# Transformer layer: self-attention, cross-attention, then routed expert feed-forward

A Trainium2 kernel in raw Bass, and a series of changes to it. Each change is traced through the code, then its result is given.

The attention phase walks 32 blocks of four 128-token tiles, 16 for self-attention and 16 for cross-attention, with one step per tile and block `b + 1` prepared while block `b` is attended. The vector engine normalises rows into the single buffer `xn`; the tensor engine transposes and projects them through `front_ps`; the scalar and vector engines copy the results into `q_bd`, `k_sb` and the two `v_bd` buffers. The softmax then passes through `score_ps`, `logit`, `probT_ps` and `probT`, `values` multiplies by `v_bd`, and `residual` adds the output to `x_all`. Each compute engine runs its own program through `schedule`, and counting semaphores such as `s_ln`, `s_xT`, `s_ve`, `s_pTe` and `s_pv`, raised on the last instruction of each stage, order the engines. The router and expert phases follow in functions of their own.

## The inputs

The reference program's inputs, by name, type and shape:

~~~text
x: float32 [128, 64, 128]
ctx_1024: float32 [128, 64, 128]
mask_Bx1xSxS2_bf1: bool [128, 1, 64, 64]
L0_attn_Wq: float32 [128, 128]
L0_attn_bq: float32 [128]
L0_attn_Wk: float32 [128, 128]
L0_attn_bk: float32 [128]
L0_attn_Wv: float32 [128, 128]
L0_attn_bv: float32 [128]
L0_attn_Wo: float32 [128, 128]
L0_attn_bo: float32 [128]
L0_xattn_Wsym: float32 [1, 64]
L0_xattn_Wq: float32 [192, 128]
L0_xattn_bq: float32 [128]
L0_xattn_Wk: float32 [192, 128]
L0_xattn_bk: float32 [128]
L0_xattn_Wv: float32 [192, 128]
L0_xattn_bv: float32 [128]
L0_xattn_Wo: float32 [128, 128]
L0_xattn_bo: float32 [128]
L0_xattn_distance_scale: float32 [1]
L0_xattn_parity_strength: float32 [1]
L0_xattn_localization_length: float32 [1]
L0_ffn_Wg: float32 [128, 8]
L0_ffn_W1: float32 [8, 128, 256]
L0_ffn_W2: float32 [8, 256, 128]
~~~

## The kernel

This version passes the check below. Parts that the changes do not touch are left out, as marked.

~~~python
from contextlib import ExitStack
import concourse.bass as bass
from concourse import mybir
from concourse.alu_op_type import AluOpType as ALU
ACT = mybir.ActivationFunctionType
F32 = mybir.dt.float32
BF16 = mybir.dt.bfloat16
I32 = mybir.dt.int32
U32 = mybir.dt.uint32
U8 = mybir.dt.uint8
AX = mybir.AxisListType
P = 128
BATCH, SEQ, D = 128, 64, 128
HEADS = 16
HD = D // HEADS
TOKENS = BATCH * SEQ
TILES = TOKENS // P
BLOCK = 4
BLOCKS = TILES // BLOCK
EXPERTS = 8
FF = 256
CAP = TOKENS // EXPERTS
SYM = 64
EPS = 1e-5
NEG = -(2.0 ** 100)
R_NORM, R_TOKEN, R_GATE, REC = D, 2 * D, 2 * D + 1, 2 * D + 2
ROUND = 8
ROUTED = -(-(TILES + EXPERTS - 1) // 8) * 8
C_IDENT = 0
C_HEAD = C_IDENT + P
C_DECAY = C_HEAD + 4
C_DIST = C_DECAY + SEQ
C_PARITY = C_DIST + SEQ
C_SAME = C_PARITY + SEQ
C_BEFORE = C_SAME + P
C_LOWER = C_BEFORE + P
C_ONES = C_LOWER + P
C_IOTA = C_ONES + P
C_REST = C_IOTA + P
C_RUN = C_REST + EXPERTS * TILES
C_TOKEN = C_RUN + EXPERTS * TILES
C_BITS = C_TOKEN + TILES
DIGITS = 15
C_PACK = C_BITS + 3 * (DIGITS + 1)
C_COLS = C_PACK + ROUTED
def constants():
# ... lines 47 to 61 left out
    c[:, C_REST:C_RUN] = np.tile(EXPERTS - np.arange(EXPERTS), TILES)[None, :]
    c[:, C_RUN:C_TOKEN] = np.tile(np.arange(TILES) > 0, EXPERTS)[None, :]
# ... lines 64 to 71 left out
NAMES = ["q", "k", "v", "o"]
def after(engine, semaphore, value):
    if isinstance(value, int) and value <= 0:
        return
    engine.wait_ge(semaphore, value)
def passed(engine, semaphore):
    engine.sem_inc(semaphore, 1)
def build(nc, a, stop_after=3):
    ctx = ExitStack()
    with ctx:
        def sb(name, shape, dt=F32):
            return ctx.enter_context(nc.sbuf_tensor(name, shape, dt))
        def sem(name):
            return ctx.enter_context(nc.semaphore(name))
# ... lines 86 to 97 left out
def attention(nc, a, x_all, cst, w1, w2, s_we, empty):
    ctx = ExitStack()
    with ctx:
        def sb(name, shape, dt=F32):
            return ctx.enter_context(nc.sbuf_tensor(name, shape, dt))
        def pb(name, shape):
            return ctx.enter_context(nc.psum_tensor(name, shape, F32))
        def sem(name):
            return ctx.enter_context(nc.semaphore(name))
# ... lines 107 to 139 left out
        k_bd = [sb(f"k_bd{i}", [P, 2, BLOCK, 4, SEQ]) for i in range(2)]
        v_bd = [sb(f"v_bd{i}", [P, 2 * BLOCK, 8, 2, HD + 1]) for i in range(2)]
        logit = [sb(f"logit{i}", [P, HEADS, SEQ]) for i in range(4)]
        top = [sb(f"top{i}", [P, HEADS]) for i in range(4)]
        probT = [sb(f"probT{i}", [P, 8, P]) for i in range(2)]
        o_sb = sb("o_sb", [P, 8, 2, HD])
        oT = sb("oT", [P, P])
        rden = sb("rden", [P, 8, 2])
        score_ps = [pb(f"score_ps{i}", [P, HEADS, SEQ]) for i in range(2)]
        probT_ps = pb("probT_ps", [P, 8, P])
        front_ps = pb("front_ps", [P, BLOCK, P])
        out_ps = pb("out_ps", [P, 512])
        o_ps = out_ps[:, 0:288].rearrange("p (m s h e) -> p m s h e", m=8, s=2, h=2)
# ... lines 153 to 170 left out
        s_xba = sem("s_xba")
        s_vz = sem("s_vz")
        s_mhalf = sem("s_mhalf")
        s_ctx = [sem(f"s_ctx{i}") for i in range(2)]
        s_mask = [sem(f"s_mask{i}") for i in range(2)]
        s_bn = sem("s_bn")
        s_stat = sem("s_stat")
        s_veps = sem("s_veps")
        s_rstd = sem("s_rstd")
        s_ln = sem("s_ln")
        s_xT = sem("s_xT")
        s_xTe = sem("s_xTe")
        s_cT = sem("s_cT")
        s_cTe = sem("s_cTe")
        s_q = sem("s_q")
        s_qe = sem("s_qe")
        s_k = sem("s_k")
        s_ke = sem("s_ke")
        s_v = sem("s_v")
        s_ve = sem("s_ve")
        s_va = sem("s_va")
        s_kbd = sem("s_kbd")
        s_mf = sem("s_mf")
        s_mb = sem("s_mb")
        s_score = sem("s_score")
        s_logit = sem("s_logit")
        s_top = sem("s_top")
        s_sub = sem("s_sub")
        s_prob = sem("s_prob")
        s_pT = sem("s_pT")
        s_pTe = sem("s_pTe")
        s_pv = sem("s_pv")
        s_rden = sem("s_rden")
        s_norm = sem("s_norm")
        s_oT = sem("s_oT")
        s_oTe = sem("s_oTe")
# ... lines 207 to 217 left out
        X_CHUNKS = [(0, 1), (1, 2), (2, 4), (4, BLOCKS)]
        N_SMALL = 5
        PAIRS = 2 * TILES
        HALF = 2
        ITERS = 2 * BLOCKS // HALF
        MID = ITERS // 2
        def schedule(engine, body, step):
            body(0, 0, 0, True)
            with engine.Fori(1, MID - 1) as it:
                body(it * HALF, 0, 0, False)
            body((MID - 1) * HALF, 0, 1, False)
            body(MID * HALF, 1, 1, False)
            with engine.Fori(MID + 1, ITERS - 1) as it:
                body(it * HALF, 1, 1, False)
            body((ITERS - 1) * HALF, 1, None, False)
        def spread_values(par, s, h):
            src = front_ps[64 * s:64 * s + 64].rearrange("p t (m h e) -> p t m h e", m=8, h=2)[:, :, :, h, :]
            dst = v_bd[par][64 * h:64 * h + 64].rearrange("p (t s) m h e -> p t s m h e", s=2)
            return dst[:, :, s, :, h, 0:HD], src
        def steps(block0, att, nxt, first):
            for u in range(HALF * BLOCK):
                h = u // BLOCK
                ahead = att if h == 0 else nxt
                yield block0 * BLOCK + u, u, block0 + h, h, u % BLOCK, att, ahead
        block = ctx.enter_context(nc.Block())
        @block.sync
        def _(sp):
            def load_x(i):
                b0, b1 = X_CHUNKS[i]
                sp.dma_start(x_all[:, b0 * BLOCK:b1 * BLOCK, :], x_dram[:, b0 * BLOCK:b1 * BLOCK, :]).then_inc(s_x[i], 16)
            load_x(0)
            sp.dma_start(cst[:, 0:C_SAME], a["cst"][:, 0:C_SAME]).then_inc(s_cst, 16)
            sp.dma_start(tab[:, 0, :], a["biases"]).then_inc(s_small, 16)
            sp.dma_start(rows32[:, :], a["rows"]).then_inc(s_small, 16)
# ... lines 252 to 270 left out
            def load(c, par):
                after(sp, s_cT, c - 1)
                sp.dma_start(ctx_in[par][:, :, :], ctx_dram[:, bass.ds(c * BLOCK, BLOCK), :]).then_inc(s_ctx[par], 16)
                after(sp, s_mf, c - 1)
                passed(sp, s_passed_s)
                sp.dma_start(mask_in[par][:, :, :], mask_dram[:, bass.ds(c * BLOCK, BLOCK), :]).then_inc(s_mask[par], 16)
            for c in range(2):
                load(c, c)
            with sp.Fori(1, BLOCKS // 2) as i:
                for par in range(2):
                    load(i * 2 + par, par)
# ... lines 282 to 288 left out
            sp.wait_ge(s_slots, 16)
            if "x3" in a:
                sp.wait_ge(s_res, 2 * TILES)
                sp.dma_start(a["x3"].rearrange("(t p) d -> p t d", p=P), x_all[:, :, :]).then_inc(s_st, 16)
                sp.wait_ge(s_st, 16)
        @block.tensor
        def _(pe):
            pe.wait_ge(s_cst, 16)
            pe.wait_ge(s_symz, 1 + 3)
            for i in range(3):
                mm = pe.matmul(out_ps[0:8, 0:D], sym_at[:, i, :], w_sym[:, i, :], start=(i == 0), stop=(i == 2))
            mm.then_inc(s_symps, 1)
            def transpose_x(b):
                pe.wait_ge(s_ln, b + 1)
                after(pe, s_ve, b)
                after(pe, s_va, b)
                for t in range(BLOCK):
                    mm = pe.transpose(front_ps[:, t, :], xn[:, t, :], ident)
                mm.then_inc(s_xT, 1)
            def transpose_ctx(b, par):
                c = b - BLOCKS
                pe.wait_ge(s_ctx[par], (c - par) * 8 + 16)
                pe.wait_ge(s_xTe, b + 1)
                for t in range(BLOCK):
                    mm = pe.transpose(front_ps[:, t, :], ctx_in[par][:, t, :], ident)
                mm.then_inc(s_cT, 1)
            def project(t, src, signal):
                out = front_ps[:, :, :].rearrange("p t c -> p (t c)")
                att, i = t // 2, t % 2
                pe.matmul(out, bt[:, 4 * att + i, :], rows[:, :], start=True, stop=False)
                pe.matmul(out, w_in[:, att, i, :], src[:, :, :, :].rearrange("d t s q -> d (t s q)"),
                          start=False, stop=True).then_inc(signal, 1)
            def project_q(b, att):
                pe.wait_ge(s_xTe, b + 1)
                if att:
                    pe.wait_ge(s_cTe, b - BLOCKS + 1)
                project(2 * att, xT, s_q)
            def project_k(b, att):
                pe.wait_ge(s_qe, b + 1)
                project(2 * att + 1, cT if att else xT, s_k)
            def project_v(b, att):
                src = cT if att else xT
                pe.wait_ge(s_ke, b + 1)
                pe.matmul(front_ps[:, :, :], rows[:, 0:P], bt[:, 4 * att + 2, :].unsqueeze(1).to_broadcast([6, BLOCK, D]),
                          start=True, stop=False, skip_group_check=True)
                for t in range(BLOCK):
                    mm = pe.matmul(front_ps[:, t, :], src[:, t, :, :].rearrange("d s q -> d (s q)"), w_v[:, att, :],
                                   start=False, stop=(t == BLOCK - 1), skip_group_check=True)
                mm.then_inc(s_v, 1)
            def front(b, par, att, slot):
                if att is None:
                    return
                if slot == 0:
                    transpose_x(b)
                elif slot == 1 and att:
                    transpose_ctx(b, par)
                elif slot == 2:
                    project_q(b, att)
                elif slot == 4:
                    project_k(b, att)
                elif slot == 6:
                    project_v(b, att)
            def scores(n, u, b, par, t, g):
# ... lines 352 to 357 left out
                                   q_bd[par][64 * j:64 * j + 64, g, t, :, :], k_bd[par][64 * j:64 * j + 64, g, t, :, :],
                                   start=True, stop=True)
                if g == 1:
                    mm.then_inc(s_score, 1)
            def transpose_probs(n, u):
                pe.wait_ge(s_prob, n + 1)
                for half in range(2):
                    after(pe, s_pTe, 2 * n - 1 + half)
                    for m in range(4 * half, 4 * half + 4):
                        mm = pe.transpose(probT_ps[:, m, :], logit[u % 4][:, 2 * m:2 * m + 2, :], ident)
                    mm.then_inc(s_pT, 1)
            def values(n, u, b):
                par, t = u // BLOCK, u % BLOCK
                after(pe, s_res, n)
                pe.wait_ge(s_ve, b + 1)
                pe.wait_ge(s_va, b + 1)
                for m in range(8):
                    if m % 4 == 0:
                        pe.wait_ge(s_pTe, 2 * n + 1 + m // 4)
                    mm = pe.matmul(o_ps[:, m], probT[u % 2][:, m, :], v_bd[par][:, 2 * t:2 * t + 2, m],
                                   start=True, stop=True)
                mm.then_inc(s_pv, 1)
            def transpose_out(n):
                pe.wait_ge(s_norm, n + 1)
                pe.transpose(oT_ps, o_sb[:, :, :, :].rearrange("p m h e -> p (m h e)"), ident).then_inc(s_oT, 1)
            def project_out(n, att):
                pe.wait_ge(s_oTe, n + 1)
                pe.matmul(y_ps, oT[:, :], w_o[:, att, :], start=True, stop=True).then_inc(s_y, 1)
            for slot in range(2 * BLOCK):
                if slot == 2:
                    pe.wait_ge(s_w[0], 16)
                    pe.wait_ge(s_bt, 16 * 6)
                    pe.wait_ge(s_rows, 1)
                front(0, 0, 0, slot)
            pe.wait_ge(s_w[1], 16)
            def body(block0, att, nxt, first):
                for n, u, b, par, t, here, ahead in steps(block0, att, nxt, first):
                    if not (first and u < 2):
                        transpose_probs(n - 2, (u - 2) % 8)
                    scores(n, u, b, par, t, 0)
                    if not (first and u < 3):
                        transpose_out(n - 3)
                    scores(n, u, b, par, t, 1)
                    if not (first and u < 3):
                        late = 0 if (att == 1 and isinstance(block0, int) and block0 == BLOCKS and u < 3) else att
                        project_out(n - 3, late)
                    front(b + 1, 1 - par, ahead, 2 * t)
                    if not (first and u < 2):
                        values(n - 2, (u - 2) % 8, b if t >= 2 else b - 1)
                    front(b + 1, 1 - par, ahead, 2 * t + 1)
            schedule(pe, body, None)
            n = PAIRS
            transpose_probs(n - 2, 6)
            transpose_out(n - 3)
            project_out(n - 3, 1)
            values(n - 2, 6, 2 * BLOCKS - 1)
            transpose_probs(n - 1, 7)
            transpose_out(n - 2)
            project_out(n - 2, 1)
            values(n - 1, 7, 2 * BLOCKS - 1)
            transpose_out(n - 1)
            project_out(n - 1, 1)
        @block.scalar
        def _(act):
# ... lines 422 to 425 left out
            def evacuate_x(b):
                after(act, s_xT, b + 1)
                act.activation(xT[:, :, :, :].rearrange("p t s q -> p t (s q)"), front_ps[:, :, :],
                               ACT.Copy).then_inc(s_xTe, 1)
            def evacuate_ctx(b):
                act.wait_ge(s_cT, b - BLOCKS + 1)
                act.activation(cT[:, :, :, :].rearrange("p t s q -> p t (s q)"), front_ps[:, :, :],
                               ACT.Copy).then_inc(s_cTe, 1)
            def quarters():
                for j in range(2):
                    for g in range(2):
                        for s in range(2):
                            yield g, s, slice(64 * j + 32 * g, 64 * j + 32 * g + 32), slice(64 * j + 32 * s,
                                                                                            64 * j + 32 * s + 32)
            def evacuate_q(b, par):
                act.wait_ge(s_q, b + 1)
                after(act, s_score, (b - 1) * BLOCK)
                for g, s, src, dst in quarters():
                    ins = act.activation(q_bd[par][dst, g, :, s, :], front_ps[src, :, 64 * s:64 * s + 64],
                                         ACT.Copy, scale=HD ** -0.5)
                ins.then_inc(s_qe, 1)
            def evacuate_k(b):
                act.wait_ge(s_k, b + 1)
                after(act, s_kbd, b)
                for g, s, src, dst in quarters():
                    ins = act.activation(k_sb[dst, g, :, :], front_ps[src, :, 64 * s:64 * s + 64], ACT.Copy)
                ins.then_inc(s_ke, 1)
            def front(b, par, att, slot):
                if att is None:
                    return
                if slot == 0:
                    evacuate_x(b)
                elif slot == 1 and att:
                    evacuate_ctx(b)
                elif slot == 2:
                    evacuate_q(b, par)
                elif slot == 4:
                    evacuate_k(b)
                elif slot == 6:
                    evacuate_v(b, par)
            def evacuate_v(b, par):
                act.wait_ge(s_v, b + 1)
                after(act, s_pv, (b - 1) * BLOCK)
                for h in range(2):
                    ins = act.activation(*spread_values(par, 1, h), ACT.Copy)
                ins.then_inc(s_va, 1)
            def exponentials(n, u):
                act.wait_ge(s_sub, n + 1)
                act.activation(logit[u % 4][:, :, :], logit[u % 4][:, :, :], ACT.Exp).then_inc(s_prob, 1)
            def evacuate_out(n):
                act.wait_ge(s_oT, n + 1)
                act.activation(oT[:, :], oT_ps, ACT.Copy).then_inc(s_oTe, 1)
            def evacuate_probs(n, u, half):
                if half == 0:
                    after(act, s_pv, n - 1)
                act.wait_ge(s_pT, 2 * n + 1 + half)
                act.activation(probT[u % 2][:, 4 * half:4 * half + 4, :], probT_ps[:, 4 * half:4 * half + 4, :],
                               ACT.Copy).then_inc(s_pTe, 1)
            for slot in range(2 * BLOCK):
                if slot == 2:
                    act.wait_ge(s_qz, 2)
                    act.wait_ge(s_vz, 6)
                front(0, 0, 0, slot)
            def body(block0, att, nxt, first):
                for n, u, b, par, t, here, ahead in steps(block0, att, nxt, first):
                    if not (first and u < 2):
                        evacuate_probs(n - 2, (u - 2) % 8, 0)
                        evacuate_probs(n - 2, (u - 2) % 8, 1)
                    if not (first and u < 3):
                        evacuate_out(n - 3)
                    if not (first and u < 1):
                        exponentials(n - 1, (u - 1) % 8)
                    front(b + 1, 1 - par, ahead, 2 * t)
                    front(b + 1, 1 - par, ahead, 2 * t + 1)
            schedule(act, body, None)
            n = PAIRS
            evacuate_probs(n - 2, 6, 0)
# ... lines 503 to 510 left out
        def _(dve):
            for i in range(2):
                dve.memset(v_bd[i][:, :, :, :, :], 0.0).then_inc(s_vz, 1)
            dve.wait_ge(s_vz, 2)
            for i in range(2):
                for h in range(2):
                    dve.memset(v_bd[i][64 * h:64 * h + 64, :, :, h, HD:HD + 1], 1.0).then_inc(s_vz, 1)
            def stats_of(n, t, b, par):
                dve.bn_stats(stats[:, t, :], x_all[:, n, :]).then_inc(s_bn, 1)
            def aggregate(b, par):
                dve.wait_ge(s_bn, BLOCK * (b + 1))
                if not isinstance(b, int) or b >= 2:
                    dve.wait_ge(s_rstd, b - 1)
                    dve.wait_ge(s_ln, b - 1)
                    passed(dve, s_passed_v)
                for t in range(BLOCK):
                    ins = dve.bn_aggr(mv[par][:, t, :], stats[:, t, :])
                ins.then_inc(s_stat, 1)
            def normalise(b, par):
                dve.wait_ge(s_rstd, b + 1)
                after(dve, s_xT, b)
                for t in range(BLOCK):
                    ins = dve.tensor_scalar(xn[:, t, :], xn_source(b, t), mv[par][:, t, 0:1], rstd[par][:, t:t + 1],
                                            ALU.subtract, ALU.mult)
                ins.then_inc(s_ln, 1)
            def tile_of(b, t):
                return (b * BLOCK + t) % TILES if isinstance(b, int) else b * BLOCK + t
            shift = [0]
            def xn_source(b, t):
                n = tile_of(b, t)
                return x_all[:, n, :] if isinstance(n, int) else x_all[:, bass.ds(n - shift[0], 1), :].rearrange(
                    "p o d -> p (o d)")
            def stat_source(b, t):
                return xn_source(b, t)
            for b in range(2):
                dve.wait_ge(s_x[b], 16)
# ... lines 547 to 551 left out
            dve.wait_ge(s_cst, 16)
            normalise(0, 0)
            dve.wait_ge(s_small, 16 * N_SMALL)
            dve.wait_ge(s_symz, 1)
# ... lines 556 to 569 left out
            dve.tensor_copy(split[:, :, 2, :], rem2[:, :, :]).then_inc(s_split, 1)
            dve.wait_ge(s_xba, 2)
            dve.reciprocal(sc[:, 1:2], sc[:, 0:1]).then_inc(s_xbias, 1)
            dve.tensor_scalar(xb1[:, :], xb1[:, :], scal[:, 0:1], None, ALU.mult).then_inc(s_xbias, 1)
            dve.wait_ge(s_xbias, 2)
            dve.scalar_tensor_tensor(out=xb2[:, :], in0=cst[:, C_PARITY:C_PARITY + SEQ], scalar=scal[:, 1:2],
                                     in1=xb1[:, :], op0=ALU.mult, op1=ALU.add).then_inc(s_xbias, 1)
            dve.tensor_scalar(xb3[:, :], cst[:, C_DIST:C_DIST + SEQ], sc[:, 1:2], None, ALU.mult).then_inc(s_xbias, 1)
            dve.wait_ge(s_xbias, 4)
            dve.tensor_tensor(xb2[:, :], xb2[:, :], xb3[:, :], ALU.subtract).then_inc(s_xbias, 1)
            dve.wait_ge(s_xbias, 5)
            dve.tensor_scalar(xbias[:, :], xb2[:, :], float(HD) ** -0.5, None, ALU.mult).then_inc(s_xbias, 1)
            def evacuate_v(b, par):
                dve.wait_ge(s_v, b + 1)
                after(dve, s_pv, (b - 1) * BLOCK)
                for h in range(2):
                    ins = dve.tensor_copy(*spread_values(par, 0, h))
                ins.then_inc(s_ve, 1)
            def front(b, par, att, t):
                if att is not None and t == BLOCK - 1:
                    evacuate_v(b, par)
            def add_bias(n, u, par, t, att):
                dve.wait_ge(s_score, n + 1)
                after(dve, s_pT, 2 * (n - 3))
                if att:
                    dve.wait_ge(s_mb, (n - t) // BLOCK - BLOCKS + 1 if isinstance(n, int) else block_of(n, t) - BLOCKS + 1)
                bias = mbias[par][:, t, :] if att else cst[:, C_DECAY:C_DECAY + SEQ]
                dve.tensor_tensor(logit[u % 4][:, :, :], score_ps[u % 2][:, :, :],
                                  bias.unsqueeze(1).to_broadcast([P, HEADS, SEQ]), ALU.add).then_inc(s_logit, 1)
            cur = [None]
            def block_of(n, t):
                return cur[0]
            def maximum(n, u):
                dve.wait_ge(s_logit, n + 1)
                dve.tensor_reduce(top[u % 4][:, :], logit[u % 4][:, :, :], AX.X, ALU.max).then_inc(s_top, 1)
            def normalise_out(n):
                dve.wait_ge(s_pv, n + 1)
                after(dve, s_norm, n)
                dve.reciprocal(rden[:, :, :], o_ps[:, :, 0, :, HD]).then_inc(s_rden, 1)
                dve.wait_ge(s_rden, n + 1)
                for s in range(2):
                    r = slice(64 * s, 64 * s + 64)
                    ins = dve.tensor_tensor(o_sb[r, :, :, :], o_ps[r, :, s, :, 0:HD],
                                            rden[r, :, :].unsqueeze(3).to_broadcast([64, 8, 2, HD]), ALU.mult)
                ins.then_inc(s_norm, 1)
            def residual(n, off, b):
                dve.wait_ge(s_bo, b + 1)
                dve.wait_ge(s_y, n + 1)
                if isinstance(n, int):
                    x = x_all[:, n % TILES, :]
                else:
                    x = x_all[:, bass.ds(n - off, 1), :].rearrange("p o d -> p (o d)")
                dve.tensor_tensor(x, x, y_ps, ALU.add).then_inc(s_res, 1)
            evacuate_v(0, 0)
            normalise(1, 1)
            def body(block0, att, nxt, first):
                static = isinstance(block0, int)
                for n, u, b, par, t, here, ahead in steps(block0, att, nxt, first):
                    cur[0] = b
                    shift[0] = TILES if att else 0
                    if not (first and u < 3):
                        residual(n - 3, TILES if att else 0, b if t == 3 else b - 1)
                    add_bias(n, u, par, t, att)
                    maximum(n, u)
                    if not (first and u < 2):
                        normalise_out(n - 2)
                    front(b + 1, 1 - par, ahead, t)
                    if t == BLOCK - 1 and not (static and b + 2 >= 2 * BLOCKS):
                        normalise(b + 2, par)
                    stats_ahead = not (static and block0 + par + 2 >= 2 * BLOCKS)
                    if stats_ahead and t < BLOCK - 1:
                        if first and par == 0 and t == 0:
                            dve.wait_ge(s_x[2], 16)
                        if t == 0:
                            dve.wait_ge(s_stat, b + 2)
                        for k in (t, t + 1) if t == BLOCK - 2 else (t,):
                            if static:
                                src = x_all[:, ((b + 2) * BLOCK + k) % TILES, :]
                            else:
                                src = x_all[:, bass.ds((b + 2) * BLOCK + k - shift[0], 1), :].rearrange("p o d -> p (o d)")
                            dve.bn_stats(stats[:, k, :], src).then_inc(s_bn, 1)
                        if t == BLOCK - 2:
                            aggregate(b + 2, par)
                if first:
                    dve.wait_ge(s_x[3], 16)
            schedule(dve, body, None)
            n = PAIRS
            residual(n - 3, 0, 2 * BLOCKS - 1)
            normalise_out(n - 2)
            residual(n - 2, 0, 2 * BLOCKS - 1)
            normalise_out(n - 1)
            residual(n - 1, 0, 2 * BLOCKS - 1)
        @block.gpsimd
        def _(pool):
# ... lines 664 to 671 left out
            def inverse_deviation(b, par):
                pool.wait_ge(s_stat, b + 1)
                after(pool, s_rstd, b)
                passed(pool, s_passed_g)
                pool.tensor_scalar(vareps[:, :], mv[par][:, :, 1], EPS, 1.0, ALU.add, ALU.mult).then_inc(s_veps, 1)
                pool.wait_ge(s_veps, b + 1)
                after(pool, s_ln, b - 1)
                pool.tensor_tensor(rstd[par][:, :], vareps[:, :], mhalf[:, :], ALU.pow).then_inc(s_rstd, 1)
            def spread_k(b, par):
# ... lines 681 to 683 left out
                for h in range(4):
                    dst = k_bd[par][:, :, :, h, :].rearrange("p g t q -> p (g t) q")
                    ins = pool.tensor_scalar(dst, k_sb[:, :, :, :].rearrange("p g t q -> p (g t) q"),
                                             cst[:, C_HEAD + h:C_HEAD + h + 1], 1.0, ALU.mult, ALU.mult)
                ins.then_inc(s_kbd, 1)
            def mask_bias(b, par):
                c = b - BLOCKS
# ... lines 691 to 697 left out
                pool.tensor_tensor(mbias[par][:, :, :], mask_f[:, :, :],
                                   xbias[:, :].unsqueeze(1).to_broadcast([P, BLOCK, SEQ]), ALU.add).then_inc(s_mb, 1)
            def front(b, par, att, slot):
                if att is None:
                    return
                if slot == 2:
                    add_out_bias(b, att)
                elif slot == 4:
                    spread_k(b, par)
                elif slot == 6 and att:
                    mask_bias(b, par)
# ... lines 709 to 716 left out
            def subtract_max(n, u):
                pool.wait_ge(s_top, n + 1)
                pool.tensor_tensor(logit[u % 4][:, :, :], logit[u % 4][:, :, :],
                                   top[u % 4][:, :].unsqueeze(2).to_broadcast([P, HEADS, SEQ]),
                                   ALU.subtract).then_inc(s_sub, 1)
# ... lines 722 to 727 left out
            def body(block0, att, nxt, first):
                static = isinstance(block0, int)
                for n, u, b, par, t, here, ahead in steps(block0, att, nxt, first):
                    if t == BLOCK - 1 and not (static and block0 + par + 2 >= 2 * BLOCKS):
                        inverse_deviation(b + 2, par)
                    subtract_max(n, u)
                    front(b + 1, 1 - par, ahead, 2 * t)
                    front(b + 1, 1 - par, ahead, 2 * t + 1)
            schedule(pool, body, None)
def router(nc, a, x_all, cst, sh):
    ctx = ExitStack()
    with ctx:
        def sb(name, shape, dt=F32):
            return ctx.enter_context(nc.sbuf_tensor(name, shape, dt))
        def pb(name, shape):
            return ctx.enter_context(nc.psum_tensor(name, shape, F32))
        def sem(name):
            return ctx.enter_context(nc.semaphore(name))
        E, HI = EXPERTS, 4
        LO = TILES // HI
# ... lines 748 to 854 left out
        UNROLL = 5
        def stored(n, u):
            return (n - u) * (16 // ROUND) + 16
        block = ctx.enter_context(nc.Block())
        @block.sync
        def _(sp):
            sp.dma_start(w_g[:, :], a["L0_ffn_Wg"]).then_inc(s_w, 16)
# ... lines 862 to 865 left out
            def inverse_deviation(b, par):
                pool.wait_ge(s_stat, b + 1)
                after(pool, s_rstd, b)
                passed(pool, s_passed_g)
                pool.tensor_scalar(vareps[:, :], mv[par][:, :, 1], EPS, 1.0, ALU.add, ALU.mult).then_inc(s_veps, 1)
                pool.wait_ge(s_veps, b + 1)
                pool.tensor_tensor(rstd[par][:, :], vareps[:, :], mhalf[:, :], ALU.pow).then_inc(s_rstd, 1)
# ... lines 873 to 877 left out
            def store(n, u):
                pool.wait_ge(s_moved, n + 1)
                pool.wait_ge(s_places, n + 1)
                passed(pool, s_passed_g)
                pool.indirect_dma_start(a["slots"], bass.IndirectOffsetOnAxis(ap=slot_of[u][:, :].bitcast(U32), axis=0),
                                        record[u][:, :], None).then_inc(s_stored[u], 16)
# ... lines 884 to 891 left out
        def _(act):
            def evacuate(b, par):
                act.wait_ge(s_xT, b + 1)
                after(act, s_lg, b - 1)
                act.activation(xT[par][:, :, :], xT_ps[par][:, :, :], ACT.Copy).then_inc(s_xTe, 1)
                act.activation(xn[:, bass.ds(b * BLOCK, BLOCK), :], xn_now[par][:, :, :], ACT.Copy).then_inc(s_kept, 1)
            def take_logits(b, par):
                act.wait_ge(s_lg, b + 1)
                act.activation(logits[:, bass.ds(b * BLOCK, BLOCK), :], logit_ps[par][:, :, :], ACT.Copy).then_inc(s_lge, 1)
            evacuate(0, 0)
            evacuate(1, 1)
# ... lines 903 to 909 left out
            act.activation(logits[:, :, :], logits[:, :, :], ACT.Exp).then_inc(s_exp, 1)
            act.wait_ge(s_kept, BLOCKS)
            def move(n, u, again):
                if again:
                    act.wait_ge(s_stored[u], stored(n, u) - 16)
                for at, rows in ((0, x_all), (R_NORM, xn)):
                    ins = act.activation(record[u][:, at:at + D], rows[:, bass.ds(n, 1), :].rearrange("p o d -> p (o d)"),
                                         ACT.Copy)
                ins.then_inc(s_moved, 1)
            for u in range(ROUND):
                move(u, u, False)
# ... lines 921 to 926 left out
            def transpose(b, par):
                pe.wait_ge(s_ln, b + 1)
                after(pe, s_xTe, b - 1)
                for t in range(BLOCK):
                    mm = pe.transpose(xT_ps[par][:, t, :], xn_now[par][:, t, :], ident)
                mm.then_inc(s_xT, 1)
            def take_logits(b, par):
                pe.wait_ge(s_xTe, b + 1)
                after(pe, s_lge, b - 1)
                for t in range(BLOCK):
                    mm = pe.matmul(logit_ps[par][:, t, :], xT[par][:, t, :], w_g[:, :], start=True, stop=True)
                mm.then_inc(s_lg, 1)
# ... lines 939 to 969 left out
        def _(dve):
            def stats_block(b, par):
# ... lines 972 to 978 left out
                for t in range(BLOCK):
                    ins = dve.bn_aggr(mv[par][:, t, :], stats[:, t, :])
                ins.then_inc(s_stat, 1)
            def normalise(b, par):
                dve.wait_ge(s_rstd, b + 1)
                after(dve, s_xT, b - 1)
                after(dve, s_kept, b - 1)
                for t in range(BLOCK):
                    x = x_all[:, bass.ds(b * BLOCK + t, 1), :].rearrange("p o d -> p (o d)")
                    ins = dve.tensor_scalar(xn_now[par][:, t, :], x, mv[par][:, t, 0:1], rstd[par][:, t:t + 1],
                                            ALU.subtract, ALU.mult)
                ins.then_inc(s_ln, 1)
            stats_block(0, 0)
            stats_block(1, 1)
# ... lines 993 to 1003 left out
            chain = [0]
            def link(ins):
                chain[0] += 1
                ins.then_inc(s_sm, 1)
                dve.wait_ge(s_sm, chain[0])
            def by_tile(x):
                return x.unsqueeze(2).to_broadcast([P, TILES, E])
            dve.wait_ge(s_lge, BLOCKS)
            link(dve.tensor_reduce(tmax[:, :], logits[:, :, :], AX.X, ALU.max))
            dve.tensor_tensor(logits[:, :, :], logits[:, :, :], by_tile(tmax[:, :]), ALU.subtract).then_inc(s_shift, 1)
# ... lines 1014 to 1027 left out
            with dve.Fori(0, DIGITS // UNROLL) as i:
                for k in range(UNROLL):
                    n = i * UNROLL + k
                    dve.wait_ge(s_cand, n + 1)
                    for c in range(3):
                        ins = dve.tensor_scalar(flags[:, c, :], lane[:, :], cand[:, c:c + 1].bitcast(F32), None, ALU.is_ge,
                                                ALU.add, accum_out=count[:, c:c + 1])
                    ins.then_inc(s_cnt, 1)
                    dve.wait_ge(s_tot, n + 1)
                    dve.scalar_tensor_tensor(out=kept[:, :], in0=count_ps[:, 0:3], scalar=float(CAP),
# ... lines 1038 to 1097 left out
            def name(i, n, u, again):
                if again:
                    dve.wait_ge(s_stored[u], stored(n, u) - 16)
                at = bass.ds(i * (ROUND // HI) + (u % HI) * LO + u // HI, 1)
                dve.tensor_copy(slot_of[u][:, :], place_i[:, at])
                dve.tensor_copy(record[u][:, R_TOKEN:R_TOKEN + 1].bitcast(I32), token_i[:, at])
                dve.tensor_copy(record[u][:, R_GATE:R_GATE + 1], gate[:, at]).then_inc(s_places, 1)
# ... lines 1105 to 1116 left out
def experts(nc, a, cst, sh):
    ctx = ExitStack()
    with ctx:
        def sb(name, shape, dt=F32):
            return ctx.enter_context(nc.sbuf_tensor(name, shape, dt))
        def pb(name, shape):
            return ctx.enter_context(nc.psum_tensor(name, shape, F32))
        def sem(name):
            return ctx.enter_context(nc.semaphore(name))
        FC = FF // P
        assert ROUTED % ROUND == 0
        ROUNDS = ROUTED // ROUND
# ... lines 1129 to 1152 left out
        BITS = EXPERTS.bit_length() - 1
        assert EXPERTS == 1 << BITS
        def experts_of(engine, n, u):
            at = (n - u) // ROUND
            return engine.value_load(sh["experts_of"][0:1, bass.ds(at, 1)], min_val=0, max_val=EXPERTS ** ROUND - 1)
        def expert(packed, u):
            return (packed >> (BITS * u)) & (EXPERTS - 1)
        def landed(n, u):
            return (n - u) * (16 // ROUND) + 16
        @block.sync
        def _(sp):
            def load(n, u):
                after(sp, s_res, n - ROUND + 1)
                sp.dma_start(record[u][:, :], a["slots"][bass.ds(n * P, P), :]).then_inc(s_gat[u], 16)
            for u in range(ROUND):
                load(u, u)
            with sp.Fori(1, ROUNDS) as i:
                for u in range(ROUND):
                    load(i * ROUND + u, u)
        @block.gpsimd
        def _(pool):
            def scatter(n, u):
                pool.wait_ge(s_res, n + 1)
                passed(pool, s_passed_g)
                pool.indirect_dma_start(a["out"], bass.IndirectOffsetOnAxis(ap=token[u][:, :].bitcast(U32), axis=0),
                                        res[u][:, :], None, bounds_check=TOKENS - 1, oob_is_err=False).then_inc(s_sca[u], 16)
# ... lines 1179 to 1187 left out
            def turn(n, u):
                pe.wait_ge(s_gat[u], landed(n, u))
                after(pe, s_xTe, n - 3)
                pe.transpose(xT_ps[u % 4][:, :], record[u][:, R_NORM:R_NORM + D], ident).then_inc(s_xT, 1)
# ... lines 1192 to 1208 left out
            def tile(n, u, first, last):
                if not last:
                    turn(n + 2, (u + 2) % ROUND)
                up(n, u)
                if not first:
                    down(n - 2, (u - 2) % ROUND)
# ... lines 1215 to 1226 left out
        def _(act):
            def gelu(n, u):
                act.wait_ge(s_h, n + 1)
                after(act, s_y, n - 3)
                act.activation(hT[u % 4][:, :, :], h_ps[u % 2][:, :, :], ACT.Gelu).then_inc(s_gelu, 1)
            packed = [None]
            def fetch(n, u):
                if u == 0:
                    packed[0] = experts_of(act, n, u)
                e = expert(packed[0], u)
                after(act, s_h, n - 3)
                act.activation(w1_now[u % 4][:, :, :], w1[:, bass.ds(e * FC, FC), :], ACT.Copy).then_inc(s_w1, 1)
            def step(n, u, left):
                gelu(n, u)
                if left > 3:
                    fetch(n + 3, (u + 3) % ROUND)
# ... lines 1243 to 1255 left out
            def evacuate(n, u):
                dve.wait_ge(s_xT, n + 1)
                after(dve, s_h, n - 3)
                dve.tensor_copy(xT[u % 4][:, :], xT_ps[u % 4][:, :]).then_inc(s_xTe, 1)
            def weigh(n, u, again):
                dve.wait_ge(s_y, n + 1)
                if again:
                    dve.wait_ge(s_sca[u], landed(n, u) - 16)
                dve.tensor_copy(token[u][:, :], record[u][:, R_TOKEN:R_TOKEN + 1].bitcast(I32))
                dve.scalar_tensor_tensor(out=res[u][:, :], in0=y_ps[u % 2][:, :], scalar=record[u][:, R_GATE:R_GATE + 1],
                                         in1=record[u][:, 0:D], op0=ALU.mult, op1=ALU.add).then_inc(s_res, 1)
            packed = [None]
            def fetch(n, u):
                if u == 0:
                    packed[0] = experts_of(dve, n, u)
                e = expert(packed[0], u)
                after(dve, s_y, n - 3)
                dve.tensor_copy(w2_now[u % 4][:, :, :], w2[:, bass.ds(e * FC, FC), :]).then_inc(s_w2, 1)
            def step(n, u, left, again):
                if left > 4:
                    evacuate(n + 4, (u + 4) % ROUND)
                weigh(n, u, again)
                if left > 4:
                    fetch(n + 4, (u + 4) % ROUND)
# ... lines 1280 to 1292 left out
_INS = ['x', 'ctx_1024', 'mask_Bx1xSxS2_bf1', 'L0_xattn_Wsym', 'L0_ffn_Wg', 'L0_ffn_W1', 'L0_ffn_W2']
# ... lines 1294 to 1306 left out
def declare(nc, arrays, stop_after=3):
    args = {n: nc.dram_tensor(f"in_{n}", v.shape, mybir.dt.from_np(v.dtype), kind="ExternalInput").ap()
            for n, v in arrays.items()}
    if stop_after < 3:
        args["x3"] = nc.dram_tensor("x3", [TOKENS, D], F32, kind="ExternalOutput").ap()
    args["slots"] = nc.dram_tensor("slots", [ROUTED * P, REC], F32, kind="Internal").ap()
    args["out"] = nc.dram_tensor("out", [TOKENS, D], F32, kind="ExternalOutput").ap()
    build(nc, args, stop_after)
def kernel(**inputs):
    import concourse.bacc as bacc
    from concourse.bass_utils import run_bass_kernel_spmd
    arrays = layout(inputs)
    nc = bacc.Bacc("TRN2", target_bir_lowering=False, num_devices=1)
    declare(nc, arrays)
    r = run_bass_kernel_spmd(nc, [{f"in_{n}": v for n, v in arrays.items()}], core_ids=[0])
    return r.results[0]["out"].reshape(BATCH, SEQ, D)
~~~

## The check

Each version is built for the chip and then run in the instruction-level simulator with its race detector on. The run must end, and the outputs must be finite and agree with the reference within bounds. A version can fail by a data race (a PSUM bank conflict among them), a semaphore race, a deadlock, NaN or inf, wrong values, a read of memory that it has not written, or a refusal by the build. The simulator fills memory that was never written with NaN and refuses most reads of bytes that still belong to an earlier tile.

## Change 1, to the kernel above

~~~diff
--- before.py
+++ after.py
@@ -484,7 +484,6 @@
             for slot in range(2 * BLOCK):
                 if slot == 2:
                     act.wait_ge(s_qz, 2)
-                    act.wait_ge(s_vz, 6)
                 front(0, 0, 0, slot)
             def body(block0, att, nxt, first):
                 for n, u, b, par, t, here, ahead in steps(block0, att, nxt, first):
~~~

The change removes the scalar engine's wait for `s_vz` to reach 6 before its first `front` calls from slot 2 on. Two things are to be checked: whether the zero memsets of `v_bd` are ordered before the scalar engine's first `evacuate_v` writes by the remaining waits, and whether the ones written at column `HD` of `v_bd` are in place before `values` reads them.

The vector program opens with two memsets of 0.0, one per `v_bd[i]`, each raising `s_vz` by one, and then `dve.wait_ge(s_vz, 2)`. The other four raises come from memsets behind that wait, so both zero fills have landed before any later vector instruction. `normalise(0, 0)` is one of those and brings `s_ln` to 1. `transpose_x(0)` waits for that count, and `evacuate_x(0)` waits for `s_xT` at 1 in slot 0. The scalar engine's `evacuate_v` stands in slot 6 of the same program, so its writes follow the zero fills.

The four memsets of 1.0 fill `HD:HD+1`, while `spread_values` addresses `0:HD`, so no evacuation touches that column. `values` waits on `pe.wait_ge(s_ve, b + 1)`, raised by vector copies queued behind those memsets. The Trainium skill's page "PSUM — Partial Sum Buffer" states that the VectorE queue is strict FIFO and that an increment attached to an engine instruction fires on its completion. A count of 1 on `s_ve` therefore means that the ones are in place.

Verdict: it passes the check.

Result: the version passed the check.

## Change 2, to the kernel above

~~~diff
--- before.py
+++ after.py
@@ -370,7 +370,6 @@
                 par, t = u // BLOCK, u % BLOCK
                 after(pe, s_res, n)
                 pe.wait_ge(s_ve, b + 1)
-                pe.wait_ge(s_va, b + 1)
                 for m in range(8):
                     if m % 4 == 0:
                         pe.wait_ge(s_pTe, 2 * n + 1 + m // 4)
~~~

The change removes the tensor engine's wait on `s_va` from `values`, leaving the waits on `s_res`, `s_ve` and `s_pTe`. Two things are to be checked: whether the `s_pTe` wait in `values` orders the scalar engine's `evacuate_v` writes to `v_bd` before the matmuls that read them, and whether `transpose_x` still overwrites `front_ps` only after both engines' `evacuate_v` have read it.

In the scalar program `evacuate_v` for block `b` stands in the slot loop before the body for block 0, and otherwise at step 4b - 1, the `t = 3` step of the block before. `evacuate_probs(n, ...)` runs two steps after `n`; for the first pair of block `b`, n = 4b, that is step 4b + 2, three steps behind. Each pair raises `s_pTe` twice, so count 2n + 1 arrives only with the first half of pair `n`. `values` waits for it at `m = 0`, before any matmul. The Trainium skill's page "TensorE: Matmul & The Clock Gate" calls the ScalarE queue strict FIFO, so that count covers the earlier `v_bd` copies. The vector half stays under `s_ve`.

`transpose_x(b)` keeps `after(pe, s_ve, b)` and `after(pe, s_va, b)`. The vector copies read partitions 0 to 63 of `front_ps` and the scalar copies 64 to 127, and each engine's increment sits on its last copy. Both counts reach `b` from block b - 1, evacuated at step 4b - 5, and the transpose stands at step 4b - 4.

Verdict: it passes the check.

Result: the version passed the check.

## Change 3, to the kernel above

~~~diff
--- before.py
+++ after.py
@@ -621,7 +621,6 @@
                     x = x_all[:, bass.ds(n - off, 1), :].rearrange("p o d -> p (o d)")
                 dve.tensor_tensor(x, x, y_ps, ALU.add).then_inc(s_res, 1)
             evacuate_v(0, 0)
-            normalise(1, 1)
             def body(block0, att, nxt, first):
                 static = isinstance(block0, int)
                 for n, u, b, par, t, here, ahead in steps(block0, att, nxt, first):
~~~

The change removes the call `normalise(1, 1)` that the vector engine makes between `evacuate_v(0, 0)` and its scheduled body. Two things are to be checked: whether `s_ln` reaches the count that `transpose_x` awaits for block 1 without depending on that transpose, and whether `xn` holds the normalised rows of block 1 when `transpose_x` reads it.

`transpose_x(1)` is the tensor engine's `front` call at step 0, placed after `scores` for pair 0, and it waits for `s_ln` at 2. Before the body only `normalise(0, 0)` raises `s_ln`, to 1. The next call is `normalise(b + 2, par)` with b = 0, at `t == BLOCK - 1`, step 3, and it waits `after(dve, s_xT, 2)`. Only `transpose_x(1)` can bring `s_xT` to 2. The count therefore depends on the transpose that awaits it.

The engines stop even sooner. The tensor engine parks at step 0 with `s_score` at 1. The vector engine passes step 0, and `add_bias` at step 1 waits for `s_score` at 2, which `scores` for pair 1 would raise behind the parked transpose. Step 3 is never reached and `s_ln` stays at 1. The scalar engine parks in `evacuate_x(1)` on `s_xT` at 2.

As for `xn`, no call normalises block 1 any more, so it holds the rows of block 0. That second fault is not met, because the transpose never issues. The kernel deadlocks on `s_ln`.

Verdict: it deadlocks.

Result: the version deadlocked.

~~~text
DeadlockException: Deadlock detected!
simulate(): machine quiescent with 30 timeline(s) still parked — deadlock:
  core 0 I-176: parked on SemWait { wait: SyncWait { sync_type: semaphore, id: 131, ant_name: Some("s_ln"), wait_mode: sem_ge_imm, wait_value: Some(2), wait_reg: None }, receive_overhead_ns: 12 }
  core 0 I-2334: parked on SemWait { wait: SyncWait { sync_type: semaphore, id: 132, ant_name: Some("s_xT"), wait_mode: sem_ge_imm, wait_value: Some(2), wait_reg: None }, receive_overhead_ns: 8 }
  core 0 I-2336: parked on DeviceAcquire { device: Engine { engine: Activation, component: WAIT_STAGE }, role: OTHER, parts: DeviceParts { mask: 65535, mode: 0 } }
  core 0 I-2338: parked on DeviceAcquire { device: Engine { engine: Activation, component: WAIT_STAGE }, role: OTHER, parts: DeviceParts { mask: 65535, mode: 0 } }
[cut]
~~~
